# A change to a kernel

A Trainium2 kernel in Tile. Each change is traced through the code before it is run; then its result is given, and at the end why.

## The inputs

From the reference program:

~~~python
kernel_name = 'mk_adaln_ffn_d1_seqx_r4_6cd185'
~~~

The reference program's inputs, by name, type and shape:

~~~text
x: float32 [64, 64, 1024]
itok_B_0_15: int32 [64]
L0_cond_weights: float32 [16, 64, 64]
L0_ffn_qweight: int32 [1024, 768]
L0_ffn_weight_scale: float32 [1024, 1]
L0_ffn_weight_zero_point: float32 [1024, 1]
L0_ffn_bias: float32 [1024]
~~~

## The kernel

This version passes the check below.

~~~python
from contextlib import ExitStack
import concourse.bass as bass
import concourse.tile as tile
from concourse import mybir
from concourse.bass import ds, ts
from concourse._compat import with_exitstack
F32 = mybir.dt.float32
F16 = mybir.dt.float16
BF = mybir.dt.bfloat16
I32 = mybir.dt.int32
U16 = mybir.dt.uint16
AF = mybir.ActivationFunctionType
ALU = mybir.AluOpType
AX = mybir.AxisListType
QUNIT = 2.0**-24
SUMS = 2.0**-13
LARGEST = 4.0
LEAST = 2.0**-100
EXPONENT = 0x7F800000
@with_exitstack
def adaln_ffn(ctx: ExitStack, tc: tile.TileContext, x, cond, cw, qw, ws, wz, bias, out):
    nc = tc.nc
    B, C, T = x.shape
    _, NK, D = cw.shape
    N = qw.shape[2]
    P = 128
    NP = B // 2
    NG = NP // 2
    KT = T // P
    LO, HI = slice(0, C), slice(C, P)
    WARM = 43
    xf = x.rearrange("(i j) c t -> (j c) i t", j=2)
    of = out.rearrange("(i j) c t -> (j c) i t", j=2)
    const = ctx.enter_context(tc.tile_pool(name="const", bufs=1))
    xp = ctx.enter_context(tc.tile_pool(name="xp", bufs=8))
    ap = ctx.enter_context(tc.tile_pool(name="ap", bufs=2))
    hp = ctx.enter_context(tc.tile_pool(name="hp", bufs=2))
    sp = ctx.enter_context(tc.tile_pool(name="sp", bufs=4))
    unpacking = ExitStack()
    qp = unpacking.enter_context(tc.tile_pool(name="qp", bufs=3))
    ps_s = ctx.enter_context(tc.tile_pool(name="ps_s", bufs=2, space=bass.MemoryType.PSUM))
    ps_o = [ctx.enter_context(tc.tile_pool(name="ps_a", bufs=1, space=bass.MemoryType.PSUM))]
    ctx.enter_context(tc.manual_schedule())
    ctx.enter_context(nc.allow_low_precision("bounds of magnitudes alone"))
    xts = {}
    def load_pair(p, ts_=slice(0, T)):
        g, i = divmod(p, 2)
        if g not in xts:
            xts[g] = xp.tile([P, 2, T], F32, name="xt")
        nc.sync.dma_start(xts[g][:, i, ts_], xf[:, p, ts_])
    def load_x(g):
        xts[g] = xp.tile([P, 2, T], F32, name="xt")
        nc.sync.dma_start(xts[g], xf[:, 2 * g : 2 * g + 2, :])
    NW = qw.shape[1] // P
    qr = qp.tile([P, NW, N], U16, name="qr", bufs=1)
    qv = qw.rearrange("h (w p) n -> h p w n", p=P)
    def load_q(w, n=1):
        nc.sync.dma_start(qr[:, w : w + n, :], qv[0, :, w : w + n, :])
    w32 = const.tile([P, NK, D], F32, name="w32")
    cb = const.tile([NK, B], I32, name="cb")
    zsb = const.tile([P, N], F32, name="zsb")
    zsc = const.tile([P, N], F32, name="zsc")
    scb = const.tile([P, N], F32, name="scb")
    bib = const.tile([P, N], F32, name="bib")
    nc.scalar.dma_start(cb, cond.partition_broadcast(NK))
    nc.sync.dma_start(w32, cw)
    load_pair(0, slice(0, T // 2))
    load_pair(0, slice(T // 2, T))
    load_pair(1)
    load_q(0)
    load_q(1)
    load_q(2, 2)
    load_q(4, 2)
    load_pair(2)
    load_pair(3)
    nc.sync.dma_start(scb, ws.rearrange("n o -> (n o)").partition_broadcast(P))
    nc.sync.dma_start(zsb, wz.rearrange("n o -> (n o)").partition_broadcast(P))
    load_x(2)
    dummy = const.tile([P, P], BF, name="dummy")
    nc.vector.memset(dummy, 1.0)
    one = const.tile([P, 2], F32, name="one")
    nc.vector.memset(one, 0.0)
    nc.scalar.activation(one, one, AF.Copy, bias=1.0)
    wbd = const.tile([P, 2, P], F32, name="wbd")
    nc.gpsimd.memset(wbd, 0.0)
    ones = const.tile([P, P], BF, name="ones")
    nc.gpsimd.memset(ones, 0.0)
    for h in (LO, HI):
        nc.gpsimd.memset(ones[h, h], SUMS)
    all_ones = const.tile([P, P], BF, name="all_ones")
    nc.gpsimd.memset(all_ones, SUMS)
    half = const.tile([P, 2], F32, name="half")
    nc.gpsimd.memset(half, 0.0)
    for j, h in enumerate((LO, HI)):
        nc.gpsimd.memset(half[h, j : j + 1], 1.0)
    spread = const.tile([NK, P], BF, name="spread")
    nc.gpsimd.memset(spread, LARGEST)
    kio_i = const.tile([NK, 1], I32, name="kio_i")
    nc.gpsimd.iota(kio_i, pattern=[[0, 1]], base=0, channel_multiplier=1)
    kio = const.tile([NK, 1], F32, name="kio")
    nc.vector.tensor_copy(kio, kio_i)
    off = const.tile([P, P], I32, name="off")
    nc.gpsimd.iota(off, pattern=[[1, P]], base=0, channel_multiplier=-1)
    eye = const.tile([P, P], BF, name="eye")
    nc.vector.tensor_scalar(eye, off, 0, None, ALU.is_equal)
    def powers(sums, up, down, least=True):
        if least:
            nc.vector.tensor_scalar(sums, sums, LEAST, None, ALU.max)
        nc.vector.tensor_scalar(
            down.bitcast(I32), sums.bitcast(I32), EXPONENT, EXPONENT, ALU.bitwise_and, ALU.bitwise_xor
        )
        nc.vector.tensor_scalar(up.bitcast(I32), sums.bitcast(I32), EXPONENT, None, ALU.bitwise_and)
    q16 = const.tile([P, KT, N], U16, name="q16")
    qT = q16.bitcast(F16)
    def unpack(kt, n=1):
        w = kt if kt < 2 else kt - 2
        to, of_ = q16[:, kt : kt + n, :], qr[:, w : w + n, :]
        if kt in (2, 3):
            nc.vector.tensor_scalar(to, of_, 6, 63, ALU.logical_shift_right, ALU.bitwise_and)
        else:
            nc.vector.tensor_scalar(to, of_, 63, None, ALU.bitwise_and)
    tab = const.tile([P, NK, 2, D], F16, name="tab")
    wup = const.tile([P, NK], F32, name="wup")
    wupb = const.tile([P, NP], F32, name="wupb")
    wdn = const.tile([P, NK], F32, name="wdn")
    wsc = qp.tile([P, NK, D], F32, name="wsc", bufs=1)
    wmx = const.tile([P, NK], BF, name="wmx")
    tmp = {}
    def weights_largest():
        nc.vector.tensor_reduce(wmx, w32, AX.X, ALU.max, apply_absolute_value=True)
    def weights_turn():
        pt = ps_s.tile([NK, P], F32, name="pt", tag="s")
        nc.tensor.matmul(pt, lhsT=wmx, rhs=eye, start=True, stop=True)
        tmp["pt"] = pt
    def weights_diagonal():
        most = const.tile([NK, 1], F32, name="most")
        nc.vector.tensor_reduce(most, tmp["pt"], AX.X, ALU.max)
        diag = const.tile([NK, NK], BF, name="diag")
        nc.vector.tensor_scalar(diag, eye[0:NK, 0:NK], most[:, 0:1], None, ALU.mult)
        tmp["diag"] = diag
    def weights_bounds():
        pw = ps_s.tile([P, NK], F32, name="pw", tag="s")
        nc.tensor.matmul(pw, lhsT=spread, rhs=tmp["diag"], start=True, stop=True)
        tmp["pw"] = pw
    def weights_powers():
        powers(tmp["pw"], wup, wdn)
    def weights_scaled():
        nc.vector.tensor_tensor(wsc, w32, wdn.unsqueeze(2).to_broadcast([P, NK, D]), ALU.mult)
    def weights_high():
        nc.scalar.copy(tab[:, :, 0, :], wsc)
    def weights_low():
        nc.vector.tensor_tensor(tab[:, :, 1, :], wsc, tab[:, :, 0, :], ALU.subtract)
    def weights_hot():
        hot = const.tile([NK, B], BF, name="hot")
        nc.vector.tensor_scalar(hot, cb, kio[:, 0:1], None, ALU.is_equal)
        up_k = const.tile([NK, NK], F32, name="up_k")
        nc.vector.tensor_tensor(up_k, wup[0:NK, :], eye[0:NK, 0:NK], ALU.mult)
        up_1 = const.tile([NK, 1], F32, name="up_1")
        nc.vector.tensor_reduce(up_1, up_k, AX.X, ALU.add)
        up_w = const.tile([NK, P], BF, name="up_w")
        nc.vector.tensor_scalar(up_w, spread, up_1[:, 0:1], None, ALU.mult)
        tmp["hot"] = up_w, hot
    def weights_of_batches():
        up_w, hot = tmp["hot"]
        pb_ = ps_s.tile([P, B], F32, name="pb_", tag="s")
        nc.tensor.matmul(pb_, lhsT=up_w, rhs=hot, start=True, stop=True)
        for j, h in enumerate((LO, HI)):
            nc.vector.tensor_scalar(
                wupb[h], pb_.rearrange("p (i j) -> p i j", j=2)[h, :, j], 1.0 / LARGEST, None, ALU.mult
            )
    wsts = {}
    conditions = {}
    def conditions_of(p):
        conditions[p] = [
            nc.sync.value_load(cb[0:1, 2 * p + j : 2 * p + j + 1], min_val=0, max_val=NK - 1) for j in range(2)
        ]
    def select_pair(p):
        g, i = divmod(p, 2)
        if i == 0:
            wsts[g] = sp.tile([P, 2, 2, 2, D], F16, name="wst")
        if p not in conditions:
            conditions_of(p)
        for j, k in enumerate(conditions[p]):
            nc.sync.dma_start(wsts[g][:, i, :, j, :], tab[:, ds(k, 1), :, :].rearrange("p o a d -> p (o a) d"))
    def select(g):
        for p in (2 * g, 2 * g + 1):
            select_pair(p)
    st = {}
    BOTH = slice(0, 2)
    def magnitudes(g, i):
        if g not in st:
            st[g] = {
                "l1": sp.tile([P, 2], BF, name="l1"),
                "u": sp.tile([P, 2], F32, name="u"),
                "hs": sp.tile([P, 2], F32, name="hs"),
                "xs": sp.tile([P, 2], F32, name="xs"),
                "up": sp.tile([P, 2], F32, name="up"),
                "down": sp.tile([P, 2], F32, name="down"),
                "hf": ap.tile([P, 2, T], F16, name="hf"),
                "lf": ap.tile([P, 2, T], F16, name="lf"),
                "xa": ap.tile([P, 2, 2, T], F16, name="xa"),
            }
        junk = ap.tile([P, T], BF, name="junk", bufs=1)
        nc.scalar.activation(junk, xts[g][:, i, :], AF.Abs, accum_out=st[g]["l1"][:, i : i + 1])
    def bounds(g, sl=BOTH):
        pl = ps_s.tile([P, 2], F32, name="pl", tag="s")
        nc.tensor.matmul(pl[:, sl], lhsT=ones, rhs=st[g]["l1"][:, sl], start=True, stop=True)
        st[g]["pl"] = pl
    def scales(g, sl=BOTH):
        powers(st[g]["pl"][:, sl], st[g]["up"][:, sl], st[g]["down"][:, sl])
    def unscales(g):
        nc.vector.scalar_tensor_tensor(st[g]["u"], st[g]["up"], 0.25 / QUNIT, wupb[:, 2 * g : 2 * g + 2], ALU.mult, ALU.mult)
    def scales_in_full(g):
        pl = st[g]["pl"]
        powers(pl, pl, st[g]["down"])
        nc.vector.scalar_tensor_tensor(st[g]["u"], pl, 0.25 / QUNIT, wupb[:, 2 * g : 2 * g + 2], ALU.mult, ALU.mult)
    ALL = slice(0, T)
    HALVES = [slice(0, T // 2), slice(T // 2, T)]
    def split_1(g, i, ts_=ALL, sums=None):
        nc.scalar.activation(
            st[g]["hf"][:, i, ts_],
            xts[g][:, i, ts_],
            AF.Copy,
            scale=st[g]["down"][:, i : i + 1],
            accum_out=st[g]["xs"][:, i : i + 1] if sums is None else sums,
        )
    def split_2(g, i, ts_=ALL):
        nc.vector.scalar_tensor_tensor(
            st[g]["lf"][:, i, ts_],
            xts[g][:, i, ts_],
            st[g]["down"][:, i : i + 1],
            st[g]["hf"][:, i, ts_],
            ALU.mult,
            ALU.subtract,
        )
    def stack_high(g, sl=BOTH, ts_=ALL):
        hf, xa = st[g]["hf"], st[g]["xa"]
        nc.sync.dma_start(xa[LO, sl, 0, ts_], hf[LO, sl, ts_])
        nc.sync.dma_start(xa[HI, sl, 1, ts_], hf[HI, sl, ts_])
    def stack_low(g, sl=BOTH, ts_=ALL):
        lf, xa = st[g]["lf"], st[g]["xa"]
        nc.sync.dma_start(xa[HI, sl, 0, ts_], lf[LO, sl, ts_])
        nc.sync.dma_start(xa[LO, sl, 1, ts_], lf[HI, sl, ts_])
    def split_sums(g):
        xs = st[g]["xs"]
        xh = sp.tile([P, 2, 2], F16, name="xh")
        for j, (h, o) in enumerate(((LO, HI), (HI, LO))):
            nc.scalar.copy(xh[h, :, j], xs[h, :])
            for i in range(2):
                s = slice(i, i + 1)
                nc.scalar.activation(xh[o, s, j], xh[h, s, j], AF.Identity, bias=xs[h, s], scale=-1.0)
        st[g]["xh"] = xh
    def feature_sums(g):
        xh = st[g]["xh"]
        pu = ps_s.tile([P, 2, 2], F32, name="pu", tag="s")
        for i in range(2):
            for a in range(2):
                nc.tensor.matmul(
                    pu[:, i, :],
                    lhsT=wsts[g][:, i, a].rearrange("p j d -> p (j d)"),
                    rhs=xh[:, i, :],
                    start=(a == 0),
                    stop=(a == 1),
                )
        st[g]["pu"] = pu
    def unscale_sums(g):
        for j, h in enumerate((LO, HI)):
            nc.vector.scalar_tensor_tensor(
                st[g]["hs"][h, :], st[g]["pu"][h, :, j], QUNIT, st[g]["u"][h, :], ALU.mult, ALU.mult
            )
    xm = {}
    wm = const.tile([P, 2, 2], F32, name="wm")
    pb = const.tile([P, 2, 2, 2], BF, name="pb")
    st[0] = {n: const.tile([P, 2], F32, name=n + "0") for n in ("xs", "u", "hs")}
    updown = const.tile([P, 2, 2, 2], F32, name="updown")
    def early_select(p):
        for j, h in enumerate((LO, HI)):
            k = nc.gpsimd.value_load(cb[0:1, 2 * p + j : 2 * p + j + 1], min_val=0, max_val=NK - 1)
            nc.gpsimd.tensor_copy(wbd[h, p, h], w32[h, ds(k, 1), :].rearrange("p o d -> p (o d)"))
    def early_weights(p):
        wl = const.tile([P, 1], F32, name=f"wl{p}")
        nc.vector.tensor_reduce(wl, wbd[:, p, :], AX.X, ALU.max, apply_absolute_value=True)
        nc.vector.tensor_scalar(wm[:, p, :], half, wl[:, 0:1], None, ALU.mult)
    def early_sums(p):
        junk = ap.tile([P, T], BF, name="junk", bufs=1)
        nc.scalar.activation(junk, xts[0][:, p, :], AF.Copy, accum_out=st[0]["xs"][:, p : p + 1])
    def early_magnitudes(p, n, ts_, eng):
        xm[p, n] = const.tile([P, 1], F32, name=f"xm{p}{n}")
        if eng is nc.scalar:
            junk = ap.tile([P, T], BF, name="junk", bufs=1)
            nc.scalar.activation(junk[:, ts_], xts[0][:, p, ts_], AF.Abs, accum_out=xm[p, n])
        else:
            nc.vector.tensor_reduce(xm[p, n], xts[0][:, p, ts_], AX.X, ALU.max, apply_absolute_value=True)
    def early_rows(p, n):
        nc.vector.tensor_scalar(pb[:, p, n, :], wm[:, p, :], xm[p, n][:, 0:1], LEAST, ALU.mult, ALU.max)
    def early_bounds(p, parts):
        pl = ps_s.tile([P, 2], F32, name="pl", tag="s")
        for n in range(parts):
            nc.tensor.matmul(pl, lhsT=all_ones, rhs=pb[:, p, n, :], start=(n == 0), stop=(n == parts - 1))
        tmp["pl"] = pl
    def early_scales(p):
        powers(tmp["pl"], updown[:, p, 0, :], updown[:, p, 1, :], least=False)
    def early_unscales(p):
        for j, h in enumerate((LO, HI)):
            nc.vector.tensor_scalar(st[0]["u"][h, p : p + 1], updown[h, p, 0, j : j + 1], 0.5 / QUNIT, None, ALU.mult)
    def early_stage1(p, ph, kts=range(KT)):
        for kt in kts:
            nc.tensor.matmul(
                ph[:, kt % ph.shape[1], :, :], lhsT=xts[0][:, p, ts(kt, P)], rhs=wbd[:, p, :], start=True, stop=True
            )
    def early_high(p, ph, kts):
        if p not in hs_pair:
            hs_pair[p] = [hp.tile([P, KT, P], F16, name="hh"), hp.tile([P, KT, P], F16, name="hl")]
        for j, h in enumerate((LO, HI)):
            nc.scalar.activation(
                hs_pair[p][0][:, kts, h], ph[:, :, j, :], AF.Copy, scale=updown[:, p, 1, j : j + 1]
            )
    def early_low(p, ph, kts):
        hh, hl = hs_pair[p]
        for j, h in enumerate((LO, HI)):
            nc.vector.scalar_tensor_tensor(
                hl[:, kts, h], ph[:, :, j, :], updown[:, p, 1, j : j + 1], hh[:, kts, h], ALU.mult, ALU.subtract
            )
    def early_feature_sums(p):
        s = slice(p, p + 1)
        pu = ps_s.tile([P, 1], F32, name="pu", tag="s")
        nc.tensor.matmul(pu, lhsT=wbd[:, p, :], rhs=st[0]["xs"][:, s], start=True, stop=True)
        nc.vector.tensor_copy(st[0]["hs"][:, s], pu)
    def early_zero_points(p):
        g, i = divmod(p, 2)
        zt = ap.tile([P, N], F32, name="zt", bufs=3)
        nc.scalar.activation(zt, zsb, AF.Copy, scale=st[g]["hs"][:, i : i + 1])
        tmp["zt", p] = zt
    def early_out(p):
        g, i = divmod(p, 2)
        nc.vector.scalar_tensor_tensor(
            pos[p], pos[p], st[g]["u"][:, i : i + 1], tmp["zt", p], ALU.mult, ALU.subtract
        )
        tmp["res", p] = late.tile([P, N], F32, name=f"res{p}")
        nc.vector.tensor_tensor(tmp["res", p], pos[p], scb, ALU.mult)
    def early_add(p):
        g, i = divmod(p, 2)
        xt = xts[g][:, i, :]
        nc.gpsimd.tensor_tensor(xt, xt, tmp["res", p], ALU.add)
    hs_pair = {}
    def stage1(p):
        g, i = divmod(p, 2)
        ph = ps_o[2].tile([P, KT, 2, D], F32, name="ph")
        for kt in range(KT):
            for j in range(2):
                for a in range(2):
                    nc.tensor.matmul(
                        ph[:, kt, j, :],
                        lhsT=st[g]["xa"][:, i, j, ts(kt, P)],
                        rhs=wsts[g][:, i, a, j, :],
                        start=(a == 0),
                        stop=(a == 1),
                    )
        return ph.rearrange("p k j d -> p k (j d)")
    def stage1_high(p, ph, kts=slice(0, KT)):
        if p not in hs_pair:
            hs_pair[p] = [hp.tile([P, KT, P], F16, name="hh"), hp.tile([P, KT, P], F16, name="hl")]
        nc.scalar.copy(hs_pair[p][0][:, kts, :], ph[:, kts, :])
    def stage1_low(p, ph, kts=slice(0, KT)):
        hh, hl = hs_pair[p]
        nc.vector.tensor_tensor(hl[:, kts, :], ph[:, kts, :], hh[:, kts, :], ALU.subtract)
    pos = {}
    def products(po, p, kts, ks, cols, at):
        for kt in kts:
            for k in ks:
                for c, a in zip(cols, at):
                    nc.tensor.matmul(
                        po[:, a],
                        lhsT=hs_pair[p][k][:, kt, :],
                        rhs=qT[:, kt, c],
                        start=(kt == 0 and k == 0),
                        stop=(kt == KT - 1 and k == 1),
                    )
    BANKS = [slice(0, 512), slice(512, N)]
    def stage2_tiles(p, kts, ks=range(2)):
        if p not in pos:
            pos[p] = ps_o[p % 2].tile([P, N], F32, name="po", tag="po")
        products(pos[p], p, kts, ks, BANKS, BANKS)
    def stage2_bank(p, n, ks=range(2)):
        if p not in pos:
            pos[p] = ps_o[p % 2].tile([P, N], F32, name="po", tag="po")
        for k in ks:
            products(pos[p], p, range(KT), [k], [BANKS[n]], [BANKS[n]])
    def stage2(p):
        for n in range(2):
            stage2_bank(p, n)
    def add_bias(p):
        g, i = divmod(p, 2)
        xt = xts[g][:, i, :]
        nc.gpsimd.tensor_tensor(xt, xt, bib, ALU.add)
    def zero_points(p):
        g, i = divmod(p, 2)
        zt = ap.tile([P, N], F32, name="zt", bufs=3)
        nc.scalar.activation(zt, zsc, AF.Copy, scale=st[g]["hs"][:, i : i + 1])
        xt = xts[g][:, i, :]
        nc.gpsimd.tensor_tensor(xt, xt, zt, ALU.subtract)
    def scale_out(p, cols=slice(0, N), po=None):
        g, i = divmod(p, 2)
        po = pos[p][:, cols] if po is None else po
        nc.vector.scalar_tensor_tensor(po, po, st[g]["u"][:, i : i + 1], scb[:, cols], ALU.mult, ALU.mult)
    def accumulate(p, cols=slice(0, N), po=None):
        g, i = divmod(p, 2)
        po = pos[p][:, cols] if po is None else po
        nc.vector.tensor_tensor(xts[g][:, i, cols], po, xts[g][:, i, cols], ALU.add)
    def store(p, cols=slice(0, N)):
        g, i = divmod(p, 2)
        nc.sync.dma_start(of[:, p, cols], xts[g][:, i, cols])
    pc = ps_s.tile([P, P], F32, name="pc", tag="s")
    FIRST, SECOND = slice(0, 1), slice(1, 2)
    LOWER, UPPER = slice(0, KT // 2), slice(KT // 2, KT)
    for _ in range(WARM):
        nc.tensor.matmul(pc, lhsT=dummy, rhs=dummy, start=True, stop=True)
    early = ExitStack()
    ps_e = early.enter_context(tc.tile_pool(name="ps_e", bufs=2, space=bass.MemoryType.PSUM))
    ph0a, ph0b = [ps_e.tile([P, KT // 2, 2, D], F32, name="ph0") for _ in range(2)]
    ph1 = ps_e.tile([P, KT, 2, D], F32, name="ph1", bufs=1)
    HALF = [slice(0, T // 2), slice(T // 2, T)]
    early_select(0)
    early_select(1)
    for n in range(2, 6):
        conditions_of(n)
    weights_largest()
    early_weights(0)
    early_magnitudes(0, 0, HALF[0], nc.scalar)
    early_stage1(0, ph0a, range(0, 4))
    early_rows(0, 0)
    early_magnitudes(0, 1, HALF[1], nc.vector)
    early_rows(0, 1)
    early_stage1(0, ph0b, range(4, 6))
    early_bounds(0, 2)
    early_stage1(0, ph0b, range(6, KT))
    early_scales(0)
    early_high(0, ph0a, LOWER)
    early_high(0, ph0b, UPPER)
    unpack(0)
    early_stage1(1, ph1)
    weights_turn()
    early_weights(1)
    unpack(1)
    early_low(0, ph0a, LOWER)
    stage2_tiles(0, range(0, 2), [0])
    weights_diagonal()
    early_low(0, ph0b, UPPER)
    early_magnitudes(1, 0, ALL, nc.scalar)
    weights_bounds()
    stage2_tiles(0, range(0, 2), [1])
    unpack(2, 2)
    weights_powers()
    early_rows(1, 0)
    early_bounds(1, 1)
    early_scales(1)
    stage2_tiles(0, range(2, 3))
    early_high(1, ph1, slice(0, KT))
    weights_scaled()
    magnitudes(1, 0)
    unpack(4, 2)
    weights_high()
    stage2_tiles(0, range(3, 4))
    early_low(1, ph1, slice(0, KT))
    early.close()
    for n in ("b", "h"):
        ps_o.append(ctx.enter_context(tc.tile_pool(name="ps_" + n, bufs=1, space=bass.MemoryType.PSUM)))
    unpack(6, 2)
    bounds(1, FIRST)
    scales(1, FIRST)
    split_1(1, 0)
    stack_high(1, FIRST)
    load_x(3)
    magnitudes(1, 1)
    stage2_tiles(0, range(4, 6))
    weights_low()
    unpacking.close()
    late = ctx.enter_context(tc.tile_pool(name="late", bufs=1))
    bounds(1, SECOND)
    scales(1, SECOND)
    split_2(1, 0)
    stack_low(1, FIRST)
    select_pair(2)
    stage2_tiles(0, range(6, KT))
    early_sums(0)
    split_1(1, 1)
    early_sums(1)
    stage2_tiles(1, range(0, 4), [0])
    early_feature_sums(0)
    early_unscales(0)
    early_unscales(1)
    early_zero_points(0)
    stage2_tiles(1, range(0, 4), [1])
    stack_high(1, SECOND)
    split_2(1, 1)
    stack_low(1, SECOND)
    select_pair(3)
    nc.sync.dma_start(bib, bias.partition_broadcast(P))
    select_pair(4)
    select_pair(5)
    weights_hot()
    early_out(0)
    stage2_tiles(1, range(4, 7))
    magnitudes(2, 0)
    split_sums(1)
    ph = stage1(2)
    stage1_high(2, ph)
    magnitudes(2, 1)
    stage2_tiles(1, range(7, KT))
    early_feature_sums(1)
    early_zero_points(1)
    stage1_low(2, ph)
    stage2_bank(2, 0, [0])
    bounds(2)
    scales(2)
    split_1(2, 0)
    weights_of_batches()
    stage2_bank(2, 0, [1])
    unscales(1)
    unscales(2)
    split_2(2, 0)
    stack_high(2, FIRST)
    stack_low(2, FIRST)
    split_1(2, 1)
    feature_sums(1)
    unscale_sums(1)
    ph = stage1(3)
    stage1_high(3, ph)
    early_out(1)
    magnitudes(3, 0)
    magnitudes(3, 1)
    split_sums(2)
    early_zero_points(2)
    stage2_bank(2, 1)
    stage1_low(3, ph)
    split_2(2, 1)
    stack_high(2, SECOND)
    stack_low(2, SECOND)
    nc.vector.tensor_tensor(zsc, zsb, scb, ALU.mult)
    load_x(4)
    early_zero_points(3)
    select(3)
    add_bias(4)
    add_bias(5)
    add_bias(0)
    add_bias(1)
    LATE = {5: (early_add, 0), 7: (early_add, 1), 9: (add_bias, 2), 11: (early_add, 2), 13: (add_bias, 3), 15: (early_add, 3)}
    def window(p):
        g, i = divmod(p, 2)
        if p + 1 < NP:
            ph = stage1(p + 1)
        if i == 1 and g + 2 < NG:
            bounds(g + 2)
        if i == 1 and g + 1 < NG:
            feature_sums(g + 1)
        if p - 1 < 4:
            early_out(p - 1)
        else:
            scale_out(p - 1)
        if i == 1 and g + 2 < NG:
            scales_in_full(g + 2)
        if i == 1 and g + 1 < NG:
            unscale_sums(g + 1)
        if p + 1 < NP:
            stage1_high(p + 1, ph)
        if p - 1 >= 4:
            accumulate(p - 1)
            store(p - 1)
        if p + 1 < NP:
            stage1_low(p + 1, ph)
        if i == 0:
            if g + 3 < NG:
                load_x(g + 3)
            if g + 1 < NG:
                split_sums(g + 1)
            if g + 2 < NG:
                magnitudes(g + 2, 0)
                magnitudes(g + 2, 1)
            if g + 1 < NG:
                add_bias(p + 2)
                add_bias(p + 3)
            if g + 2 < NG:
                select(g + 2)
        else:
            if g + 2 < NG:
                for n in range(2):
                    split_1(g + 2, n)
                    split_2(g + 2, n)
                stack_high(g + 2)
                stack_low(g + 2)
            if g + 1 < NG:
                zero_points(p + 1)
                zero_points(p + 2)
        if p in LATE:
            what, n = LATE[p]
            what(n)
            if what is early_add:
                store(n)
        if p < NP - 1:
            stage2(p)
    for p in range(3, NP):
        window(p)
    p = NP - 1
    for cols, pool, tag in ((slice(0, 512), ps_o[1], "po"), (slice(512, 768), ps_o[2], "ph"), (slice(768, N), ps_o[0], "po")):
        po = pool.tile([P, cols.stop - cols.start], F32, name="pe", tag=tag)
        products(po, p, range(KT), range(2), [cols], [slice(0, cols.stop - cols.start)])
        scale_out(p, cols, po)
        accumulate(p, cols, po)
        store(p, cols)
_FIELDS = 4
def _by_field(a):
    return a.reshape(*a.shape[:-1], -1, _FIELDS).swapaxes(-1, -2).reshape(a.shape)
def _by_feature(a):
    return a.reshape(*a.shape[:-1], _FIELDS, -1).swapaxes(-1, -2).reshape(a.shape)
def _twice(a):
    return a[None].repeat(2, 0).transpose(0, 2, 1, 3).reshape(-1, len(a), a.shape[2])
def _words(a):
    halves = a.astype("<i4", copy=False).reshape(len(a), -1, 3).view("<u2").reshape(len(a), -1, 3, 2)
    return _by_field(halves.transpose(3, 2, 1, 0).reshape(2, -1, len(a)))
_LAYOUTS = {
    "x": _by_field,
    "itok_B_0_15": lambda a: a,
    "L0_cond_weights": _twice,
    "L0_ffn_qweight": _words,
    "L0_ffn_weight_scale": lambda a: _by_field(a[:, 0])[:, None],
    "L0_ffn_weight_zero_point": lambda a: _by_field(a[:, 0])[:, None],
    "L0_ffn_bias": _by_field,
}
_OUTS = [((64, 64, 1024), "float32")]
def kernel(**inputs):
    import numpy as _np
    import concourse.bacc as _bacc
    import concourse.tile as _tile
    from concourse import mybir as _mybir
    from concourse.bass_utils import run_bass_kernel_spmd as _run
    nc = _bacc.Bacc("TRN2", target_bir_lowering=False, num_devices=1)
    arrays, args = {}, []
    for name, layout in _LAYOUTS.items():
        a = _np.ascontiguousarray(layout(_np.ascontiguousarray(inputs[name])))
        arrays[f"in_{name}_dram"] = a
        args.append(nc.dram_tensor(f"in_{name}_dram", a.shape, _mybir.dt.from_np(a.dtype), kind="ExternalInput").ap())
    for i, (shape, dtype) in enumerate(_OUTS):
        dt = _mybir.dt.from_np(_np.dtype(dtype))
        args.append(nc.dram_tensor(f"out_{i}_dram", shape, dt, kind="ExternalOutput").ap())
    with _tile.TileContext(nc) as tc:
        adaln_ffn(tc, *args)
    r = _run(nc, [arrays], core_ids=[0])
    got = tuple(_np.ascontiguousarray(_by_feature(_np.asarray(r.results[0][f"out_{i}_dram"]))) for i in range(len(_OUTS)))
    return got[0]
~~~

## The check

Each version is built for the chip and then run in the instruction-level simulator with its race detector on. The run must end, and the outputs must be finite and agree with the reference within bounds. A version can fail by a data race, a semaphore race, a deadlock, NaN or inf, wrong values, a read of memory that it has not written, or a refusal by the build. The simulator fills memory that was never written with NaN and refuses most reads of bytes that still belong to an earlier tile. Tile gives a tile its slot at its first write; tiles of one tag take their slots in the order in which the code first writes them, while other ready work may be reordered; a deadlock over slots is found when the kernel is built.

## Change 1, to the kernel above

~~~diff
--- before.py
+++ after.py
@@ -449,63 +449,63 @@
     early_magnitudes(1, 0, ALL, nc.scalar)
     weights_bounds()
     stage2_tiles(0, range(0, 2), [1])
+    early_sums(0)
     unpack(2, 2)
     weights_powers()
     early_rows(1, 0)
+    stage2_tiles(0, range(2, 3))
     early_bounds(1, 1)
     early_scales(1)
-    stage2_tiles(0, range(2, 3))
+    stage2_tiles(0, range(3, 4))
+    magnitudes(1, 0)
     early_high(1, ph1, slice(0, KT))
+    unpack(4, 2)
     weights_scaled()
-    magnitudes(1, 0)
-    unpack(4, 2)
+    stage2_tiles(0, range(4, 5))
+    bounds(1, FIRST)
+    unpack(6, 2)
+    scales(1, FIRST)
     weights_high()
-    stage2_tiles(0, range(3, 4))
+    stage2_tiles(0, range(5, KT))
     early_low(1, ph1, slice(0, KT))
     early.close()
     for n in ("b", "h"):
         ps_o.append(ctx.enter_context(tc.tile_pool(name="ps_" + n, bufs=1, space=bass.MemoryType.PSUM)))
-    unpack(6, 2)
-    bounds(1, FIRST)
-    scales(1, FIRST)
     split_1(1, 0)
     stack_high(1, FIRST)
-    load_x(3)
-    magnitudes(1, 1)
-    stage2_tiles(0, range(4, 6))
+    split_2(1, 0)
+    stack_low(1, FIRST)
     weights_low()
     unpacking.close()
     late = ctx.enter_context(tc.tile_pool(name="late", bufs=1))
-    bounds(1, SECOND)
-    scales(1, SECOND)
-    split_2(1, 0)
-    stack_low(1, FIRST)
     select_pair(2)
-    stage2_tiles(0, range(6, KT))
-    early_sums(0)
-    split_1(1, 1)
-    early_sums(1)
+    magnitudes(1, 1)
+    load_x(3)
     stage2_tiles(1, range(0, 4), [0])
     early_feature_sums(0)
     early_unscales(0)
     early_unscales(1)
+    stage2_tiles(1, range(0, 4), [1])
+    bounds(1, SECOND)
+    scales(1, SECOND)
+    split_1(1, 1)
+    stack_high(1, SECOND)
     early_zero_points(0)
-    stage2_tiles(1, range(0, 4), [1])
-    stack_high(1, SECOND)
     split_2(1, 1)
     stack_low(1, SECOND)
+    early_out(0)
+    early_sums(1)
+    magnitudes(2, 0)
     select_pair(3)
     nc.sync.dma_start(bib, bias.partition_broadcast(P))
     select_pair(4)
     select_pair(5)
     weights_hot()
-    early_out(0)
     stage2_tiles(1, range(4, 7))
-    magnitudes(2, 0)
-    split_sums(1)
     ph = stage1(2)
     stage1_high(2, ph)
     magnitudes(2, 1)
+    split_sums(1)
     stage2_tiles(1, range(7, KT))
     early_feature_sums(1)
     early_zero_points(1)
~~~

### Trace

1. The diff, in order.
 - `early_sums(0)` moves up: ScalarE, tag `junk`, `st[0]["xs"][:, 0:1]`.
 - `stage2_tiles(0, …)` is regrouped to 2, 3, 4, 5..7, all before `early.close()`: PSUM `ps_a`, `q16`, `hs_pair[0]`.
 - `magnitudes(1, 0)`, `unpack(4, 2)`, `bounds(1, FIRST)`, `unpack(6, 2)`, `scales(1, FIRST)` move up: tag `s`, `qr`, `q16`, `st[1]`.
 - `split_2(1, 0)` and `stack_low(1, FIRST)` now precede `weights_low()` and the opening of `late`.
 - `magnitudes(1, 1)` and `load_x(3)` follow `select_pair(2)`.
 - `bounds/scales(1, SECOND)`, `split_1(1, 1)`, `stack_high(1, SECOND)` come after `stage2_tiles(1, 0..3, [1])`.
 - `early_out(0)`, `early_sums(1)`, `magnitudes(2, 0)` move above `select_pair(3)`; `split_sums(1)` moves below `magnitudes(2, 1)`.

2. Does the product loop for pair 0 still cover each tile once, with data? kt 0,1 k=0, then kt 0,1 k=1, then 2, 3, 4, then 5, 6, 7 with both k. `start` is true only at kt 0, k 0, and `stop` at kt 7, k 1, so each of two banks holds one chain of 16 matmuls. `unpack(2, 2)` precedes kt 2 and 3. `unpack(4, 2)` reads `qr` rows 2,3 before kt 4. `unpack(6, 2)` reads rows 4,5 before 5..7. Both halves of `early_low(0, …)` are above. All operands are written first.

3. Can tag `s` (two slots) wait on a later reader? First writes run: `pc`, pl(early 0), `pt`, `pw`, pl(early 1), pl(1 FIRST), `pu`(0), pl(1 SECOND), `pu`(1), pl(2).
 - pl(early 1) takes `pt`'s slot; its reader `weights_diagonal` is earlier.
 - pl(1 FIRST) takes `pw`'s; `weights_powers` has already been emitted.
 - `pu`(0) takes pl(early 1)'s, read by `early_scales(1)`.
 - pl(1 SECOND) takes pl(1 FIRST)'s; `scales(1, FIRST)` is far above.
 - `pu`(1) and pl(2) follow readers likewise.
 Every slot wait points backward, so no cycle forms here.

4. Are the names right? `tmp["pl"]` is set and read in adjacent calls. `st[1]["pl"]` is rebound by SECOND only after `scales(1, FIRST)` consumed the first tile. Each tile has only its own column written, and the scales read only that column. `unscales(1)` later reads both columns of `up`, both written by then.

5. PSUM pools: `ps_s` 2 banks, `ps_a` 2, `ps_e` 1+1+2, which is 8. After the close, `ps_b` and `ps_h` take 2 each. The last readers of `ph1`, `early_high(1)` and `early_low(1)`, still come before `early.close()`. Pair 1's products need `ps_o[1]` and run after the append. Pair 0's products use only `ps_o[0]`, which exists from the start.

6. Does anything in `qp` get used after `unpacking.close()`? `qr` is last read by `unpack(6, 2)`, and `wsc` by `weights_high()` and `weights_low()`, all before the close. `late`'s first write is in `early_out(0)`, later, and Tile's release dependencies order the reuse. `load_x(3)` after the opening uses `xp`, already reserved.

7. Group 1 splitting. First half: `magnitudes(1, 0)`, `bounds`, `scales`, `split_1`, `stack_high`, `split_2`, `stack_low`; `down[:, 0]` precedes both splits and `hf` precedes `split_2`. Second half: `magnitudes(1, 1)`, `bounds`, `scales`, `split_1(1, 1)`, `stack_high`, `split_2`, `stack_low`. Here `split_1(1, 1)` did move past nothing that it feeds. `stage1(2)` follows the FIRST stacks and `select_pair(2)`; `stage1(3)` follows SECOND and `select_pair(3)`. `tab` is whole, high and low, before `select_pair(2)`.

8. Sums for group 0: `early_sums(0)` precedes `early_feature_sums(0)`, and `early_sums(1)` precedes `early_feature_sums(1)`. Both read `xts[0]` before `add_bias(0)` changes it. `early_out(0)` needs `u` from `early_unscales(0)`, `zt` from `early_zero_points(0)`, finished `pos[0]` and `scb`: all above. It finishes before the new `po` for pair 2 in `ps_a`.

9. SBUF rotations: `ap` tags `hf`, `lf`, `xa` hold groups 1 and 2 in two slots; moving `magnitudes(2, 0)` adds no third. `junk` with one slot has only ScalarE writers and no reader. `hh`/`hl`: pair 2 is third, reusing pair 0's slot after its products ended. `split_sums(1)` reads `xs` of both halves and still precedes `feature_sums(1)`.

10. SP queue: the FIRST stacks, `select_pair(2)`, `load_x(3)`, the SECOND stacks, `select_pair(3)` each wait for work emitted earlier. `conditions` 2..5 are preloaded; `xt` has eight slots, group 3 is the fourth. No operand type or shape is new.

11. Forecast: no fault found. The riskiest moved access is `bounds(1, FIRST)` reusing the slot of `pw`, closed by the earlier `weights_powers()`. Next is the later `weights_low()`, closed by its place above `unpacking.close()`. The version should pass.

Verdict before the run: it passes the check (chance of passing: 95 in 100).

### Result

The version passed the check.

## Why change 1 passed

A near version read memory that it had not written, or went out of bounds:

~~~text
RuntimeError: Attempt to read data for sbuf tensor q16_132 (id: 27) accessed memory that's uninitialized
~~~

From that version to this one:

~~~diff
--- before.py
+++ after.py
@@ -457,27 +457,28 @@
     early_bounds(1, 1)
     early_scales(1)
-    stage2_tiles(0, range(3, 6))
+    stage2_tiles(0, range(3, 4))
+    magnitudes(1, 0)
     early_high(1, ph1, slice(0, KT))
+    unpack(4, 2)
     weights_scaled()
-    magnitudes(1, 0)
-    unpack(4, 2)
+    stage2_tiles(0, range(4, 5))
+    bounds(1, FIRST)
+    unpack(6, 2)
+    scales(1, FIRST)
     weights_high()
+    stage2_tiles(0, range(5, KT))
     early_low(1, ph1, slice(0, KT))
     early.close()
     for n in ("b", "h"):
         ps_o.append(ctx.enter_context(tc.tile_pool(name="ps_" + n, bufs=1, space=bass.MemoryType.PSUM)))
-    unpack(6, 2)
-    bounds(1, FIRST)
-    scales(1, FIRST)
     split_1(1, 0)
     stack_high(1, FIRST)
-    magnitudes(1, 1)
-    stage2_tiles(0, range(6, KT))
+    split_2(1, 0)
+    stack_low(1, FIRST)
     weights_low()
     unpacking.close()
     late = ctx.enter_context(tc.tile_pool(name="late", bufs=1))
-    split_2(1, 0)
-    stack_low(1, FIRST)
     select_pair(2)
+    magnitudes(1, 1)
     load_x(3)
     stage2_tiles(1, range(0, 4), [0])
@@ -485,16 +486,15 @@
     early_unscales(0)
     early_unscales(1)
-    early_zero_points(0)
     stage2_tiles(1, range(0, 4), [1])
     bounds(1, SECOND)
     scales(1, SECOND)
     split_1(1, 1)
-    early_out(0)
     stack_high(1, SECOND)
+    early_zero_points(0)
     split_2(1, 1)
     stack_low(1, SECOND)
+    early_out(0)
     early_sums(1)
     magnitudes(2, 0)
-    split_sums(1)
     select_pair(3)
     nc.sync.dma_start(bib, bias.partition_broadcast(P))
@@ -506,4 +506,5 @@
     stage1_high(2, ph)
     magnitudes(2, 1)
+    split_sums(1)
     stage2_tiles(1, range(7, KT))
     early_feature_sums(1)
~~~

The easiest place to break is the order of unpacking and multiplying for pair 0. The code decides it: `products` reads `qT[:, kt, c]`, a bitcast of `q16`, so each `unpack` must be issued before the products that use its tiles. `manual_schedule()` is in force. An emitted read that comes before the first write has nothing to wait for.

The near version issued `stage2_tiles(0, range(3, 6))` while only tiles 0 to 3 of `q16` had been written; `unpack(4, 2)` came later. The matmuls of kt 4 and 5 therefore read bytes without a writer. The message names the tensor, `q16_132`, and "uninitialized"; it gives no tile index, so kt 4 as the first bad one follows from the code.

Here that group is split. `stage2_tiles(0, range(3, 4))` needs only `unpack(2, 2)`. `unpack(4, 2)` then stands before `stage2_tiles(0, range(4, 5))`, and `unpack(6, 2)` before `stage2_tiles(0, range(5, KT))`. All eight tiles are written before use, and kt 0 with k 0 still starts the chain that kt 7 with k 1 stops.

The other moved work keeps producers above readers: `weights_low()` stays above `unpacking.close()` and `select_pair(2)`, and both `split_1` calls of group 1 precede `split_sums(1)`.

On a chip. No chip run of this version is shown, and a pass in the simulator leaves that open.

The trace in hindsight. The forecast was right. Step 2 decided it: it placed `unpack(2, 2)`, `unpack(4, 2)` and `unpack(6, 2)` before their products and recounted the `qr` rows correctly.

Step 1 is false in "`early_sums(1)`, `magnitudes(2, 0)` move above `select_pair(3)`": `early_sums(1)` already stood above `select_pair(3)` and moved down. Step 4 is false in "set and read in adjacent calls": for pair 0, `early_stage1(0, ph0b, range(6, KT))` stands between `early_bounds(0, 2)` and `early_scales(0)`; no other call writes `tmp["pl"]` there.

Step 11 named the slot of `pw` as riskiest; the near run points to `q16` instead. The pass settles, for the check, the slot order of tag `s` and the pool reuse.

To carry over. When matmul groups over a table unpacked in pieces are regrouped or moved earlier under a manual schedule, list for each k-tile the `unpack` that writes it and confirm that it is issued before the first product reading that tile.
